# A change to a kernel

A Trainium2 kernel in Tile for eight cores. Each change is traced through the code before it is run; then its result is given, and at the end why.

## The inputs

From the reference program:

~~~python
kernel_name = 'mk_flamingo_gated_d1_seqx_r4_ce8df3'
~~~

The reference program's inputs, by name, type and shape, before any split over the cores:

~~~text
x: bfloat16 [4, 512, 512]
ctx_1024: bfloat16 [4, 512, 256]
g_xattn: bfloat16 [1]
g_ffn: bfloat16 [1]
L0_xattn_in_proj_w: bfloat16 [512, 256]
L0_xattn_conv_w: bfloat16 [512, 4]
L0_xattn_conv_b: bfloat16 [512]
L0_xattn_x_proj_w: bfloat16 [48, 512]
L0_xattn_dt_proj_w: bfloat16 [512, 16]
L0_xattn_dt_proj_b: bfloat16 [512]
L0_xattn_A_log: bfloat16 [512, 16]
L0_xattn_D: bfloat16 [512]
L0_ffn_gate_w: bfloat16 [16, 512]
L0_ffn_w13: bfloat16 [16, 704, 512]
L0_ffn_w2: bfloat16 [16, 512, 352]
L0_ffn_sw13: bfloat16 [1408, 512]
L0_ffn_sw2: bfloat16 [512, 704]
~~~

## The kernel

This version passes the check below.

~~~python
from concourse import mybir
import concourse.bass as bass
from concourse.masks import make_identity
from concourse.replica_groups import get_cc_xor_peer_info
F32 = mybir.dt.float32
BF = mybir.dt.bfloat16
I32 = mybir.dt.int32
ALU = mybir.AluOpType
AF = mybir.ActivationFunctionType
ET = mybir.EngineType
B2 = ("core_a", "core_b")
L = 128
NCH = 4
G = 8
EARLY = (8, 0, 1, 2, 3)
LATE = (4, 5, 6, 7)
ORDER = EARLY + LATE
def input_shard_spec():
    return {
        "x": (B2, None, None),
        "ctx_1024": (B2, None, None),
        "L0_xattn_dt_proj_w": ("hbm", None),
        "L0_xattn_dt_proj_b": ("hbm",),
        "L0_xattn_A_log": ("hbm", None),
        "L0_xattn_D": ("hbm",),
        "L0_ffn_w13": ("hbm", None, None),
        "L0_ffn_w2": ("hbm", None, None),
        "L0_ffn_sw2": (None, "hbm"),
    }
def kernel(tc, ins, outs):
    nc = tc.nc
    out = outs[0]
    pid = nc.partition_id()
    half = pid % 2
    own = half * 256
    oth = 256 - own
    sides = (own, oth)
    x = ins["x"]
    ctx = ins["ctx_1024"]
    w13 = ins["L0_ffn_w13"]
    w2 = ins["L0_ffn_w2"]
    sw13 = ins["L0_ffn_sw13"]
    sw2 = ins["L0_ffn_sw2"]
    inw = ins["L0_xattn_in_proj_w"]
    cwd = ins["L0_xattn_conv_w"]
    cbd = ins["L0_xattn_conv_b"]
    xpd = ins["L0_xattn_x_proj_w"]
    gw = ins["L0_ffn_gate_w"]
    ALL = [list(range(8))]
    def bcast(ap, shape):
        return ap.broadcast_to(shape)
    with tc.sbuf_pool(name="const", bufs=1) as cp, tc.sbuf_pool(name="work", bufs=2) as wp, tc.tile_pool(name="dram", bufs=1, space=bass.MemoryType.DRAM) as dp, tc.psum_pool(name="ps", bufs=1) as pb, tc.manual_schedule(engines={ET.PE, ET.DVE, ET.Activation, ET.Pool, ET.SP}):
        pro_cm = tc.sbuf_pool(name="pro", bufs=1)
        pro = pro_cm.__enter__()
        def s1tile(shape, dt):
            return pb.tile(shape, dt, name="s1", tag="s1", bufs=2)
        def gutile(shape, dt):
            return pb.tile(shape, dt, name="gu", tag="gu", bufs=4)
        cn = pro.tile([128, 4, 256], BF, name="cn")
        wn = pro.tile([128, 4, 256], BF, name="wn")
        cw = pro.tile([128, 4, 4], BF, name="cw")
        cbr = cp.tile([1, 2, 256], BF, name="cbr")
        xpn = pro.tile([48, 2, 256], BF, name="xpn")
        dtn = pro.tile([128, 2, 16], BF, name="dtn")
        dtT = cp.tile([17, 256], BF, name="dtT")
        Al = pro.tile([128, 2, 16], BF, name="Al")
        Dv = pro.tile([128, 2, 1], BF, name="Dv")
        gx = pro.tile([128, 2], BF, name="gx")
        xe = pro.tile([128, 2, 512], BF, name="xe")
        xtok = cp.tile([128, 4, 512], BF, name="xtok")
        gn = pro.tile([16, 512], BF, name="gn")
        nc.sync.dma_start(out=cn[:], in_=ctx[0, :, :].rearrange("(a p) d -> p a d", p=128))
        for i, o in enumerate(sides):
            nc.scalar.dma_start(out=wn[:, 2 * i:2 * i + 2, :], in_=inw[bass.ds(o, 256), :].rearrange("(a p) d -> p a d", p=128))
        for i, o in enumerate(sides):
            nc.gpsimd.dma_start(out=cw[:, 2 * i:2 * i + 2, :], in_=cwd[bass.ds(o, 256), :].rearrange("(a p) d -> p a d", p=128))
        nc.sync.dma_start(out=dtn[:], in_=ins["L0_xattn_dt_proj_w"][:, :].rearrange("(a p) r -> p a r", p=128))
        nc.sync.dma_start(out=Al[:], in_=ins["L0_xattn_A_log"][:, :].rearrange("(a p) r -> p a r", p=128))
        for i, o in enumerate(sides):
            nc.scalar.dma_start(out=cbr[:, i, :], in_=cbd[bass.ds(o, 256)].rearrange("(o e) -> o e", o=1))
        for i, o in enumerate(sides):
            nc.scalar.dma_start(out=xpn[:, i, :], in_=xpd[:, bass.ds(o, 256)])
        nc.sync.dma_start(out=dtT[16:17, :], in_=ins["L0_xattn_dt_proj_b"][:].rearrange("(o e) -> o e", o=1))
        nc.sync.dma_start(out=xe[:], in_=x[0, bass.ds(own, 256), :].rearrange("(a p) l -> p a l", p=128))
        nc.gpsimd.dma_start(out=gx[:, 0:1], in_=ins["g_xattn"][:].rearrange("(o e) -> o e", o=1).broadcast_to([128, 1]))
        nc.gpsimd.dma_start(out=gx[:, 1:2], in_=ins["g_ffn"][:].rearrange("(o e) -> o e", o=1).broadcast_to([128, 1]))
        nc.gpsimd.dma_start(out=Dv[:], in_=ins["L0_xattn_D"][:].rearrange("(a p o) -> p a o", p=128, o=1))
        W13 = [cp.tile([128, 4, 704], BF, name=f"w13_{e}") for e in range(9)]
        W2 = [cp.tile([128, 3, 512], BF, name=f"w2_{e}") for e in range(9)]
        def load_expert(e):
            if e < 8:
                nc.sync.dma_start_transpose(out=W13[e][:], in_=w13[e, :, :])
                s2 = w2[e, :, :]
            else:
                for i in range(2):
                    nc.sync.dma_start_transpose(out=W13[e][:, :, 352 * i:352 * i + 352], in_=sw13[bass.ds(half * 352 + 704 * i, 352), :])
                s2 = sw2[:, :]
            nc.sync.dma_start_transpose(out=W2[e][:, 0:2, :], in_=s2[:, 0:256])
            nc.sync.dma_start_transpose(out=W2[e][:, 2, :], in_=s2[:, 224:352])
        identf = pro.tile([128, 128], F32, name="identf")
        make_identity(nc, identf[:])
        ident = cp.tile([128, 128], BF, name="ident")
        nc.vector.tensor_copy(ident[:], identf[:])
        nc.gpsimd.dma_start(out=xtok[:], in_=x[0, :, :].rearrange("(a p) l -> p a l", p=128))
        nc.gpsimd.dma_start(out=gn[0:8, :], in_=gw[bass.ds(half * 8, 8), :])
        nc.gpsimd.dma_start(out=gn[8:16, :], in_=gw[bass.ds(8 - half * 8, 8), :])
        ones = cp.tile([128, 128], BF, name="ones")
        nc.vector.memset(ones[:], 1.0)
        onr = cp.tile([1, 256], BF, name="onr")
        nc.vector.memset(onr[:], 1.0)
        dta = cp.tile([17, 512], BF, name="dta")
        nc.vector.memset(dta[:], 1.0)
        xs = cp.tile([128, 4, 515], BF, name="xs")
        nc.vector.memset(xs[:, :, 0:3], 0.0)
        diag = cp.tile([128, 16, 128], BF, name="diag")
        diagD = cp.tile([128, 2, 128], BF, name="diagD")
        tg = cp.tile([128, 2], F32, name="tg")
        An = cp.tile([128, 2, 16], F32, name="An")
        hT = cp.tile([128, 2, 4, 128], BF, name="hT")
        hTf = hT[:].rearrange("p k a b -> p k (a b)")
        WT = cp.tile([128, 2, 4, 128], BF, name="WT")
        xpT = cp.tile([128, 4, 48], BF, name="xpT")
        gT = cp.tile([128, 4, 16], BF, name="gT")
        U = cp.tile([128, 4, 512], BF, name="U")
        sz = cp.tile([128, 2, 512], BF, name="sz")
        delta = cp.tile([128, 2, 512], F32, name="delta")
        du = cp.tile([128, 2, 512], BF, name="du")
        hlast = cp.tile([128, 2, 16], BF, name="hlast")
        dAs = cp.tile([128, 4, G, L], F32, name="dAs")
        fa = dAs[:].rearrange("p a g l -> p (a g l)").bitcast(BF).rearrange("p (u r f) -> p u r f", r=8, u=2)
        bcd = dp.tile([NCH, 32, L], BF, name="bcd")
        yfs = [cp.tile([128, 2, 256], BF, name=f"yf{c}") for c in range(NCH)]
        def ident_b(n):
            return ident[:].rearrange("p (o b) -> p o b", o=1).broadcast_to([128, n, 128])
        def rsqrt(v):
            ve = wp.tile([128, 1], F32, name="rq_ve")
            nc.vector.tensor_scalar(ve[:], v, 1e-5, None, ALU.add)
            y = wp.tile([128, 1], F32, name="rq_y")
            sh = wp.tile([128, 1], I32, name="rq_sh")
            nc.vector.tensor_scalar(sh[:], ve[:].bitcast(I32), 1, None, ALU.arith_shift_right)
            nc.vector.tensor_scalar(y[:].bitcast(I32), sh[:], -1.0, 1597463007.0, ALU.mult, ALU.add)
            a = wp.tile([128, 1], F32, name="rq_a")
            for _ in range(3):
                nc.vector.scalar_tensor_tensor(a[:], y[:], -0.5, y[:], ALU.mult, ALU.mult)
                nc.vector.tensor_tensor(a[:], a[:], ve[:], ALU.mult)
                nc.vector.scalar_tensor_tensor(y[:], a[:], 1.5, y[:], ALU.add, ALU.mult)
            return y
        def layernorm_stats(src):
            mv = wp.tile([128, 2], F32, name="mv")
            st = wp.tile([128, 6], F32, name="st")
            nc.vector.bn_stats(st[:], src)
            nc.vector.bn_aggr(mv[:], st[:])
            return mv, rsqrt(mv[:, 1:2])
        BC = {}
        ready = set()
        def load_bc(c):
            BC[c] = []
            for g in range(2):
                BCt = wp.tile([128, 2, G, L], BF, name="BC", bufs=4)
                nc.gpsimd.dma_start(out=BCt[:].rearrange("p s n l -> p s (n l)"), in_=bcd[c, :, :].rearrange("(o s n) l -> o s (n l)", o=1, s=2)[:, :, 1024 * g:1024 * g + 1024].broadcast_to([128, 2, 1024]))
                BC[c].append(BCt)
        def pre(cs, n, gs):
            for q in range(0, 4, gs):
                p1 = gutile([128, gs, n], F32)
                for j in range(gs):
                    for k in range(2):
                        nc.tensor.matmul(p1[:, j, :], WT[:, k, q + j, :], hTf[:, k, cs:cs + n], start=(k == 0), stop=(k == 1))
                nc.scalar.activation(xs[:, q:q + gs, 3 + cs:3 + cs + n], p1[:], AF.Copy)
                yield
                p2 = gutile([128, gs, n], F32)
                for j in range(gs):
                    eb = q + j
                    nc.tensor.matmul(p2[:, j, :], cbr[:, eb // 2, 128 * (eb % 2):128 * (eb % 2) + 128], onr[:, 0:n], start=True, stop=False)
                    for k in range(4):
                        nc.tensor.matmul(p2[:, j, :], diag[:, 4 * eb + k, :], xs[:, eb, cs + k:cs + k + n], start=False, stop=(k == 3))
                th = wp.tile([128, gs, n], F32, name="th", bufs=1)
                nc.scalar.activation(th[:], p2[:], AF.Tanh, scale=0.5)
                nc.vector.scalar_tensor_tensor(U[:, q:q + gs, cs:cs + n], th[:], 1.0, p2[:], ALU.add, ALU.mult)
                yield
            p3 = gutile([32, n], F32)
            for eb in range(4):
                nc.tensor.matmul(p3[:], xpT[:, eb, 16:48], U[:, eb, cs:cs + n], start=(eb == 0), stop=(eb == 3))
            p4 = gutile([16, n], F32)
            for eb in range(4):
                nc.tensor.matmul(p4[:], xpT[:, eb, 0:16], U[:, eb, cs:cs + n], start=(eb == 0), stop=(eb == 3))
            bc = wp.tile([32, n], BF, name="bc")
            nc.scalar.activation(bc[:], p3[:], AF.Copy)
            for c in range(cs // L, (cs + n) // L):
                nc.gpsimd.dma_start(out=bcd[c, :, :], in_=bc[:, c * L - cs:c * L - cs + L])
            nc.scalar.activation(dta[0:16, cs:cs + n], p4[:], AF.Copy)
            p5 = gutile([128, 2, n], F32)
            for eb in range(2):
                nc.tensor.matmul(p5[:, eb, :], dtT[:, 128 * eb:128 * eb + 128], dta[:, cs:cs + n], start=True, stop=True)
            t = wp.tile([128, 2, n], F32, name="sp", bufs=1)
            nc.scalar.activation(t[:], p5[:], AF.Abs)
            nc.scalar.activation(t[:], t[:], AF.Exp, scale=-1.0)
            nc.scalar.activation(t[:], t[:], AF.Ln, bias=1.0)
            yield
            nc.vector.scalar_tensor_tensor(delta[:, :, cs:cs + n], p5[:], 0.0, t[:], ALU.max, ALU.add)
            nc.vector.scalar_tensor_tensor(du[:, :, cs:cs + n], delta[:, :, cs:cs + n], 0.5, U[:, 0:2, cs:cs + n], ALU.mult, ALU.mult)
            ready.update(range(cs // L, (cs + n) // L))
            yield
        def exps(s, hf):
            c, g, eb = s // 4, s % 4 // 2, s % 2
            for j in range(4 * hf, 4 * hf + 4):
                n = g * G + j
                nc.scalar.activation(dAs[:, s % 4, j, :], delta[:, eb, c * L:c * L + L], AF.Exp, scale=An[:, eb, n:n + 1])
        def pair_allgather(cc, sem, dst, src):
            for arm in tc.SwitchCoreId([ET.Pool], n=128):
                r = arm.logical % 8
                for dx in (0, 1):
                    pi = get_cc_xor_peer_info(arm.logical, dx, node_id_4=arm.node_id_4)
                    ms = [e for e in range(16) if pi.peer_dma_mask >> e & 1]
                    take = ms[0:8] if dx == 0 else ms[-8:]
                    mask = sum(1 << e for e in take)
                    cc.remote_dma(dst[:, r % 2], src[:], remote_sem=sem, pid=pi.peer_pid, routing_id=pi.peer_routing_id, dma_engine_mask=mask)
            cc.wait_inc(sem, 16, acquire=[dst[:]])
        def scans():
            pend = []
            yp = {}
            def flush():
                for c, eb, hc, last in pend:
                    for j in range(4):
                        nc.tensor.matmul(yp[c][:, eb, :], ident[:], hc[:, j, :], start=False, stop=(last and j == 3), skip_group_check=True)
                pend.clear()
            def finish(c):
                cs = c * L
                yg = wp.tile([128, 2, L], BF, name="yg")
                nc.vector.scalar_tensor_tensor(yg[:], yp[c][:], tg[:, 0:1], sz[:, :, cs:cs + L], ALU.mult, ALU.mult)
                pt = s1tile([128, 2, 128], BF)
                for eb in range(2):
                    nc.tensor.transpose(pt[:, eb, :], yg[:, eb, :], ident[:])
                ys = wp.tile([128, 256], BF, name="ys")
                nc.scalar.activation(ys[:].rearrange("p (a b) -> p a b", a=2), pt[:], AF.Copy)
                with tc.collective(replica_groups=ALL, shared_outs=[yfs[c][:]], sems=1, alternate_barrier_sems=True) as cc:
                    pair_allgather(cc, cc.sems[0], yfs[c], ys)
            for s in range(4 * NCH):
                c, g, eb = s // 4, s % 4 // 2, s % 2
                cs = c * L
                if s % 4 == 0 and c > 0:
                    flush()
                db = wp.tile([128, G, L], BF, name="db")
                h = wp.tile([128, G, L], BF, name="h", bufs=3)
                for hf in range(2):
                    if s + 2 < 4 * NCH and (s + 2) // 4 in ready:
                        exps(s + 2, hf)
                    elif s + 2 < 4 * NCH:
                        late.append((s + 2, hf))
                    if hf == 0:
                        nc.vector.tensor_tensor(db[:], du[:, eb:eb + 1, cs:cs + L].broadcast_to([128, G, L]), BC[c][g][:, 0, :, :], ALU.mult)
                    for j in range(4 * hf, 4 * hf + 4):
                        n = g * G + j
                        init = 0.0 if c == 0 else hlast[:, eb, n:n + 1]
                        nc.vector.tensor_tensor_scan(h[:, j, :], dAs[:, s % 4, j, :], db[:, j, :], init, ALU.mult, ALU.add)
                    hx = 2 * (s % 4) + hf
                    hc = wp.tile([128, 4, L], BF, name="hc", bufs=4)
                    onv = (c > 0 and hx in (1, 2, 3)) or (c == NCH - 1 and hx == 7)
                    eng = nc.vector if onv else nc.gpsimd
                    eng.tensor_tensor(hc[:], h[:, 4 * hf:4 * hf + 4, :], BC[c][g][:, 1, 4 * hf:4 * hf + 4, :], ALU.mult)
                    if c > 0 and hx == 6 and c + 1 < NCH:
                        load_bc(c + 1)
                    if hf == 1 and c + 1 < NCH:
                        nc.gpsimd.tensor_copy(hlast[:, eb, g * G:g * G + G], h[:, :, L - 1])
                    if not (hx == 0 and c > 0):
                        flush()
                    if hx == 0:
                        if c > 0:
                            finish(c - 1)
                        yp[c] = pb.tile([128, 2, L], F32, name="yp")
                        for e2 in range(2):
                            nc.tensor.matmul(yp[c][:, e2, :], diagD[:, e2, :], U[:, e2, cs:cs + L], start=(e2 == 0), stop=False, skip_group_check=True)
                    pend.append((c, eb, hc, hx == 7))
                    yield
            flush()
            finish(NCH - 1)
            nc.gpsimd.memset(dAs[:], 0.0)
        late = []
        def moe(u, mp):
            yf = yfs[u]
            x1 = mp.tile([128, 512], F32, name="x1", bufs=2)
            nc.vector.tensor_tensor(x1[:], yf[:].rearrange("p a b -> p (a b)"), xtok[:, u, :], ALU.add)
            mv, rs = layernorm_stats(x1[:])
            hn = mp.tile([128, 512], BF, name="hn")
            nc.vector.tensor_scalar(hn[:], x1[:], mv[:, 0:1], rs[:], ALU.subtract, ALU.mult)
            pt = s1tile([128, 4, 128], BF)
            for k in range(4):
                nc.tensor.transpose(pt[:, k, :], hn[:, 128 * k:128 * k + 128], ident[:])
            hT2 = mp.tile([128, 4, L], BF, name="hT2")
            nc.scalar.activation(hT2[:], pt[:], AF.Copy)
            pl = s1tile([128, 16], F32)
            for k in range(4):
                nc.tensor.matmul(pl[:], hT2[:, k, :], gT[:, k, :], start=(k == 0), stop=(k == 3))
            xh = mp.tile([128, 512], F32, name="xh")
            nc.scalar.activation(xh[:], x1[:], AF.Copy, scale=0.5)
            t8 = mp.tile([128, 8], F32, name="t8")
            nc.vector.max(t8[:], pl[:])
            nm = mp.tile([128, 1], F32, name="nm")
            nc.vector.tensor_scalar(nm[:], t8[:, 0:1], -1.0, None, ALU.mult)
            ex = mp.tile([128, 16], F32, name="ex")
            Z = mp.tile([128, 1], F32, name="Z")
            nc.scalar.activation(ex[:], pl[:], AF.Exp, bias=nm[:], accum_out=Z[:])
            yield
            me = mp.tile([128, 16], F32, name="me")
            S = mp.tile([128, 1], F32, name="S")
            nc.vector.scalar_tensor_tensor(me[:], pl[:], t8[:, 5:6], ex[:], ALU.is_ge, ALU.mult, accum_out=S[:])
            rd = mp.tile([128, 1], F32, name="rd")
            nc.vector.scalar_tensor_tensor(rd[:], Z[:], 1e-20, S[:], ALU.mult, ALU.add)
            nc.vector.reciprocal(rd[:], rd[:])
            cm = mp.tile([128, 8], BF, name="cm")
            nc.vector.tensor_scalar(cm[:], me[:, 0:8], rd[:], None, ALU.mult)
            dg = mp.tile([128, 8, 128], BF, name="dg", bufs=1)
            nc.vector.tensor_tensor(dg[:], ident_b(8), cm[:].rearrange("p (a o) -> p a o", o=1).broadcast_to([128, 8, 128]), ALU.mult)
            cbc = mp.tile([128, 8, L], BF, name="cbc")
            for q in range(2):
                pc = s1tile([128, 4, 128], F32)
                nc.tensor.matmul(pc[:], ones[:], dg[:, 4 * q:4 * q + 4, :], start=True, stop=True)
                nc.scalar.activation(cbc[:, 4 * q:4 * q + 4, :], pc[:], AF.Copy)
            yield
            state = {}
            def second(idx):
                e, act = state.pop(idx)
                if idx == 0:
                    state["acc"] = pb.tile([128, 512], F32, name="acc")
                for k in range(3):
                    nc.tensor.matmul(state["acc"][:], act[:, k, :], W2[e][:, k, :], start=(idx == 0 and k == 0), stop=(idx == 8 and k == 2))
            for idx, e in enumerate(ORDER):
                pg = gutile([128, 3, L], F32)
                pu = gutile([128, 3, L], F32)
                for t, base in ((pg, 0), (pu, 352)):
                    for m, i0 in enumerate((0, 128, 224)):
                        for k in range(4):
                            nc.tensor.matmul(t[:, m, :], W13[e][:, k, base + i0:base + i0 + 128], hT2[:, k, :], start=(k == 0), stop=(k == 3))
                th = mp.tile([128, 3, L], BF, name="tht")
                nc.scalar.activation(th[:], pg[:], AF.Tanh, scale=0.5)
                us = mp.tile([128, 3, L], BF, name="us")
                nc.scalar.activation(us[:], pu[:], AF.Copy)
                s = mp.tile([128, 3, L], BF, name="s")
                nc.vector.scalar_tensor_tensor(s[:], th[:], 1.0, pg[:], ALU.add, ALU.mult)
                if e < 8:
                    nc.vector.tensor_tensor(s[:], s[:], cbc[:, e:e + 1, :].broadcast_to([128, 3, L]), ALU.mult)
                act = mp.tile([128, 3, L], BF, name="act")
                nc.vector.tensor_tensor(act[:], s[:], us[:], ALU.mult)
                state[idx] = (e, act)
                if idx > 0:
                    second(idx - 1)
                yield
            second(8)
            part = mp.tile([128, 512], BF, name="part", bufs=3)
            nc.vector.scalar_tensor_tensor(part[:], state["acc"][:], tg[:, 1:2], xh[:], ALU.mult, ALU.add)
            parts[u] = part
        parts = {}
        def send_to_root(cc, sem, dst, src):
            for arm in tc.SwitchCoreId([ET.Pool], n=128):
                r = arm.logical % 8
                base = arm.logical - r
                pi = get_cc_xor_peer_info(arm.logical, r, node_id_4=arm.node_id_4)
                cc.remote_dma(dst[:, r], src[:], remote_sem=sem, pid=pi.peer_pid, routing_id=pi.peer_routing_id, dma_engine_mask=pi.peer_dma_mask)
                if r == 0:
                    total = sum(get_cc_xor_peer_info(base + q, q, node_id_4=arm.node_id_4).peer_dma_mask.bit_count() for q in range(8))
                    cc.wait_inc(sem, total, acquire=[dst])
        def final(us, mp):
            with tc.collective(replica_groups=ALL, shared_outs=[fa[:, i] for i in range(len(us))], sems=len(us), alternate_barrier_sems=True) as cc:
                for i, u in enumerate(us):
                    send_to_root(cc, cc.sems[i], fa[:, i], parts[u])
            for i, u in enumerate(us):
                fo = mp.tile([128, 4, 512], BF, name="fo", bufs=1)
                pv = fa[:, i].rearrange("p (b h) f -> p b h f", h=2)
                nc.vector.tensor_tensor(fo[:], pv[:, :, 0, :], pv[:, :, 1, :], ALU.add)
                nc.sync.dma_start(out=out[:, u * L:u * L + L, :].rearrange("b p f -> p b f"), in_=fo[:])
        for k in range(2):
            t = gutile([128, 4, 128], BF)
            for lb in range(4):
                nc.tensor.transpose(t[:, lb, :], cn[:, lb, 128 * k:128 * k + 128], ident[:])
            nc.vector.tensor_copy(hT[:, k, :, :], t[:])
        for k in range(2):
            t = gutile([128, 4, 128], BF)
            for eb in range(4):
                nc.tensor.transpose(t[:, eb, :], wn[:, eb, 128 * k:128 * k + 128], ident[:])
            nc.scalar.activation(WT[:, k, :, :], t[:], AF.Copy)
        nc.vector.tensor_tensor(diag[:].rearrange("p (e k) b -> p e k b", k=4), ident[:].rearrange("p (o q b) -> p o q b", o=1, q=1).broadcast_to([128, 4, 4, 128]), cw[:].rearrange("p e (k o) -> p e k o", o=1).broadcast_to([128, 4, 4, 128]), ALU.mult)
        for e in EARLY:
            load_expert(e)
        pA = pre(0, 128, 4)
        next(pA)
        t = s1tile([128, 4, 48], BF)
        for k in range(4):
            nc.tensor.transpose(t[:, k, :], xpn[:, k // 2, 128 * (k % 2):128 * (k % 2) + 128], ident[0:48, 0:48])
        nc.vector.tensor_scalar(xpT[:], t[:], 0.5, None, ALU.mult)
        t = s1tile([16, 2, 128], BF)
        for k in range(2):
            nc.tensor.transpose(t[:, k, :], dtn[:, k, :], ident[:])
        nc.vector.tensor_copy(dtT[0:16, :].rearrange("p (a b) -> p a b", a=2), t[:])
        nc.scalar.activation(An[:], Al[:], AF.Exp)
        nc.vector.tensor_scalar(An[:], An[:], -1.0, None, ALU.mult)
        next(pA)
        next(pA)
        load_bc(0)
        next(pA)
        exps(0, 0)
        exps(0, 1)
        exps(1, 0)
        exps(1, 1)
        zs = []
        for eb in range(2):
            mv, rs = layernorm_stats(xe[:, eb, :])
            z = pro.tile([128, 512], F32, name="z", bufs=2)
            nc.vector.tensor_scalar(z[:], xe[:, eb, :], mv[:, 0:1], rs[:], ALU.subtract, ALU.mult)
            zs.append(z)
        Dvf = pro.tile([128, 2], F32, name="Dvf")
        nc.vector.tensor_scalar(Dvf[:], Dv[:, :, 0], 0.5, None, ALU.mult)
        for eb in range(2):
            nc.vector.tensor_scalar(diagD[:, eb, :], ident[:], Dvf[:, eb:eb + 1], None, ALU.mult)
        nc.scalar.activation(tg[:], gx[:], AF.Tanh)
        ths = []
        for eb in range(2):
            th = pro.tile([128, 512], BF, name="thz", bufs=2)
            nc.scalar.activation(th[:], zs[eb][:], AF.Tanh, scale=0.5)
            ths.append(th)
        S = scans()
        pB = pre(128, 128, 4)
        pC = pre(256, 256, 2)
        def catch_up():
            keep = []
            for s, hf in late:
                if s // 4 in ready:
                    exps(s, hf)
                else:
                    keep.append((s, hf))
            late[:] = keep
        next(S)
        nc.vector.tensor_scalar(tg[:], tg[:], 0.5, None, ALU.mult)
        for eb in range(2):
            nc.vector.scalar_tensor_tensor(sz[:, eb, :], ths[eb][:], 1.0, zs[eb][:], ALU.add, ALU.mult)
        t = s1tile([128, 4, 16], BF)
        for k in range(4):
            nc.tensor.transpose(t[:, k, :], gn[:, 128 * k:128 * k + 128], ident[0:16, 0:16])
        nc.scalar.activation(gT[:], t[:], AF.Copy)
        for _ in range(7):
            next(pB, None)
            catch_up()
            next(S)
        for _ in pB:
            pass
        load_bc(1)
        catch_up()
        for e in EARLY:
            nc.gpsimd.memset(W2[e][0:32, 2, :], 0.0)
        pro_cm.__exit__(None, None, None)
        with tc.sbuf_pool(name="moew", bufs=2) as mp:
            next(S)
            for e in LATE:
                load_expert(e)
            for _ in range(5):
                next(pC, None)
                catch_up()
                next(S)
            for e in LATE:
                nc.gpsimd.memset(W2[e][0:32, 2, :], 0.0)
            heads = {}
            def head(u):
                heads[u] = moe(u, mp)
                next(heads[u])
                return heads[u]
            head(0)
            next(heads[0])
            alive = True
            for u in range(NCH):
                for idx in range(9):
                    next(heads[u])
                    for _ in pC:
                        break
                    catch_up()
                    if alive:
                        alive = next(S, "end") != "end"
                    if idx == 5 and u + 1 < NCH:
                        head(u + 1)
                    if idx == 6 and u + 1 < NCH:
                        next(heads[u + 1])
                next(heads[u], None)
                if u == 2:
                    final((0, 1), mp)
            final((2, 3), mp)
~~~

## The check

Each version is built for the chip and then run in the instruction-level simulator with its race detector on. The run must end, and the outputs must be finite and agree with the reference within bounds. A version can fail by a data race, a semaphore race, a deadlock, NaN or inf, wrong values, a read of memory that it has not written, or a refusal by the build. The simulator fills memory that was never written with NaN and refuses most reads of bytes that still belong to an earlier tile. Tile gives a tile its slot at its first write; tiles of one tag take their slots in the order in which the code first writes them, while other ready work may be reordered; a deadlock over slots is found when the kernel is built.

## Change 1, to the kernel above

~~~diff
--- before.py
+++ after.py
@@ -56,6 +56,12 @@
             return pb.tile(shape, dt, name="s1", tag="s1", bufs=2)
         def gutile(shape, dt):
             return pb.tile(shape, dt, name="gu", tag="gu", bufs=4)
+        identf = pro.tile([128, 128], F32, name="identf")
+        make_identity(nc, identf[:])
+        ident = cp.tile([128, 128], BF, name="ident")
+        nc.vector.tensor_copy(ident[:], identf[:])
+        warm = pro.tile([128, 1], F32, name="warm")
+        nc.scalar.activation(warm[:], identf[:, 0:1], AF.Tanh)
         cn = pro.tile([128, 4, 256], BF, name="cn")
         wn = pro.tile([128, 4, 256], BF, name="wn")
         cw = pro.tile([128, 4, 4], BF, name="cw")
@@ -97,10 +103,6 @@
                 s2 = sw2[:, :]
             nc.sync.dma_start_transpose(out=W2[e][:, 0:2, :], in_=s2[:, 0:256])
             nc.sync.dma_start_transpose(out=W2[e][:, 2, :], in_=s2[:, 224:352])
-        identf = pro.tile([128, 128], F32, name="identf")
-        make_identity(nc, identf[:])
-        ident = cp.tile([128, 128], BF, name="ident")
-        nc.vector.tensor_copy(ident[:], identf[:])
         nc.gpsimd.dma_start(out=xtok[:], in_=x[0, :, :].rearrange("(a p) l -> p a l", p=128))
         nc.gpsimd.dma_start(out=gn[0:8, :], in_=gw[bass.ds(half * 8, 8), :])
         nc.gpsimd.dma_start(out=gn[8:16, :], in_=gw[bass.ds(8 - half * 8, 8), :])
@@ -132,33 +134,57 @@
         yfs = [cp.tile([128, 2, 256], BF, name=f"yf{c}") for c in range(NCH)]
         def ident_b(n):
             return ident[:].rearrange("p (o b) -> p o b", o=1).broadcast_to([128, n, 128])
-        def rsqrt(v):
-            ve = wp.tile([128, 1], F32, name="rq_ve")
-            nc.vector.tensor_scalar(ve[:], v, 1e-5, None, ALU.add)
-            y = wp.tile([128, 1], F32, name="rq_y")
-            sh = wp.tile([128, 1], I32, name="rq_sh")
-            nc.vector.tensor_scalar(sh[:], ve[:].bitcast(I32), 1, None, ALU.arith_shift_right)
-            nc.vector.tensor_scalar(y[:].bitcast(I32), sh[:], -1.0, 1597463007.0, ALU.mult, ALU.add)
-            a = wp.tile([128, 1], F32, name="rq_a")
+        def ln_stats_ops(srcs, res, pool):
+            n = len(srcs)
+            mv = pool.tile([128, n, 2], F32, name="mv")
+            sts = [pool.tile([128, 6], F32, name=f"st{i}") for i in range(n)]
+            ve = pool.tile([128, n], F32, name="rq_ve")
+            hv = pool.tile([128, n], F32, name="rq_hv")
+            sh = pool.tile([128, n], I32, name="rq_sh")
+            y = pool.tile([128, n], F32, name="rq_y")
+            a = pool.tile([128, n], F32, name="rq_a")
+            ops = []
+            for i in range(n):
+                ops.append(lambda i=i: nc.vector.bn_stats(sts[i][:], srcs[i]))
+            for i in range(n):
+                ops.append(lambda i=i: nc.vector.bn_aggr(mv[:, i, :], sts[i][:]))
+            ops.append(lambda: nc.vector.tensor_scalar(ve[:], mv[:, :, 1], 1e-5, None, ALU.add))
+            ops.append(lambda: nc.vector.tensor_scalar(sh[:], ve[:].bitcast(I32), 1, None, ALU.arith_shift_right))
+            ops.append(lambda: nc.vector.tensor_scalar(hv[:], ve[:], -0.5, None, ALU.mult))
+            ops.append(lambda: nc.vector.tensor_scalar(y[:].bitcast(I32), sh[:], -1.0, 1597463007.0, ALU.mult, ALU.add))
             for _ in range(3):
-                nc.vector.scalar_tensor_tensor(a[:], y[:], -0.5, y[:], ALU.mult, ALU.mult)
-                nc.vector.tensor_tensor(a[:], a[:], ve[:], ALU.mult)
-                nc.vector.scalar_tensor_tensor(y[:], a[:], 1.5, y[:], ALU.add, ALU.mult)
-            return y
-        def layernorm_stats(src):
-            mv = wp.tile([128, 2], F32, name="mv")
-            st = wp.tile([128, 6], F32, name="st")
-            nc.vector.bn_stats(st[:], src)
-            nc.vector.bn_aggr(mv[:], st[:])
-            return mv, rsqrt(mv[:, 1:2])
+                ops.append(lambda: nc.vector.tensor_tensor(a[:], y[:], y[:], ALU.mult))
+                ops.append(lambda: nc.vector.tensor_tensor(a[:], a[:], hv[:], ALU.mult))
+                ops.append(lambda: nc.vector.scalar_tensor_tensor(y[:], a[:], 1.5, y[:], ALU.add, ALU.mult))
+            res.append((mv, y))
+            return ops
         BC = {}
         ready = set()
+        bcs = {}
+        fill = []
+        def pop_fill(k=1):
+            for _ in range(k):
+                if fill:
+                    fill.pop(0)()
+        def bc_dma(c, g):
+            BCt = wp.tile([128, 2, G, L], BF, name="BC", bufs=4)
+            nc.gpsimd.dma_start(out=BCt[:].rearrange("p s n l -> p s (n l)"), in_=bcd[c, :, :].rearrange("(o s n) l -> o s (n l)", o=1, s=2)[:, :, 1024 * g:1024 * g + 1024].broadcast_to([128, 2, 1024]))
+            return BCt
+        def bc_pe(c, g):
+            BCt = wp.tile([128, 2, G, L], BF, name="BC", bufs=4)
+            for sd in range(2):
+                for q in range(2):
+                    p = gutile([128, 4, L], F32)
+                    for j in range(4):
+                        row = 16 * sd + g * G + 4 * q + j
+                        nc.tensor.matmul(p[:, j, :], ident[0:32, row:row + 1].broadcast_to([32, 128]), bcs[c][:, 0:L], start=True, stop=True)
+                    if sd == 0:
+                        nc.vector.tensor_copy(BCt[:, sd, 4 * q:4 * q + 4, :], p[:])
+                    else:
+                        nc.scalar.activation(BCt[:, sd, 4 * q:4 * q + 4, :], p[:], AF.Copy)
+            return BCt
         def load_bc(c):
-            BC[c] = []
-            for g in range(2):
-                BCt = wp.tile([128, 2, G, L], BF, name="BC", bufs=4)
-                nc.gpsimd.dma_start(out=BCt[:].rearrange("p s n l -> p s (n l)"), in_=bcd[c, :, :].rearrange("(o s n) l -> o s (n l)", o=1, s=2)[:, :, 1024 * g:1024 * g + 1024].broadcast_to([128, 2, 1024]))
-                BC[c].append(BCt)
+            BC[c] = [bc_dma(c, 0), bc_dma(c, 1)]
         def pre(cs, n, gs):
             for q in range(0, 4, gs):
                 p1 = gutile([128, gs, n], F32)
@@ -175,22 +201,25 @@
                         nc.tensor.matmul(p2[:, j, :], diag[:, 4 * eb + k, :], xs[:, eb, cs + k:cs + k + n], start=False, stop=(k == 3))
                 th = wp.tile([128, gs, n], F32, name="th", bufs=1)
                 nc.scalar.activation(th[:], p2[:], AF.Tanh, scale=0.5)
+                yield
                 nc.vector.scalar_tensor_tensor(U[:, q:q + gs, cs:cs + n], th[:], 1.0, p2[:], ALU.add, ALU.mult)
-                yield
+            yield
+            p4 = gutile([16, n], F32)
+            for eb in range(4):
+                nc.tensor.matmul(p4[:], xpT[:, eb, 0:16], U[:, eb, cs:cs + n], start=(eb == 0), stop=(eb == 3))
             p3 = gutile([32, n], F32)
             for eb in range(4):
                 nc.tensor.matmul(p3[:], xpT[:, eb, 16:48], U[:, eb, cs:cs + n], start=(eb == 0), stop=(eb == 3))
-            p4 = gutile([16, n], F32)
-            for eb in range(4):
-                nc.tensor.matmul(p4[:], xpT[:, eb, 0:16], U[:, eb, cs:cs + n], start=(eb == 0), stop=(eb == 3))
+            nc.scalar.activation(dta[0:16, cs:cs + n], p4[:], AF.Copy)
             bc = wp.tile([32, n], BF, name="bc")
             nc.scalar.activation(bc[:], p3[:], AF.Copy)
-            for c in range(cs // L, (cs + n) // L):
-                nc.gpsimd.dma_start(out=bcd[c, :, :], in_=bc[:, c * L - cs:c * L - cs + L])
-            nc.scalar.activation(dta[0:16, cs:cs + n], p4[:], AF.Copy)
+            bcs[cs // L] = bc
             p5 = gutile([128, 2, n], F32)
             for eb in range(2):
                 nc.tensor.matmul(p5[:, eb, :], dtT[:, 128 * eb:128 * eb + 128], dta[:, cs:cs + n], start=True, stop=True)
+            for c in range(cs // L, (cs + n) // L):
+                nc.gpsimd.dma_start(out=bcd[c, :, :], in_=bc[:, c * L - cs:c * L - cs + L])
+            yield
             t = wp.tile([128, 2, n], F32, name="sp", bufs=1)
             nc.scalar.activation(t[:], p5[:], AF.Abs)
             nc.scalar.activation(t[:], t[:], AF.Exp, scale=-1.0)
@@ -205,7 +234,7 @@
             for j in range(4 * hf, 4 * hf + 4):
                 n = g * G + j
                 nc.scalar.activation(dAs[:, s % 4, j, :], delta[:, eb, c * L:c * L + L], AF.Exp, scale=An[:, eb, n:n + 1])
-        def pair_allgather(cc, sem, dst, src):
+        def send_pair(cc, sem, dst, src):
             for arm in tc.SwitchCoreId([ET.Pool], n=128):
                 r = arm.logical % 8
                 for dx in (0, 1):
@@ -214,102 +243,126 @@
                     take = ms[0:8] if dx == 0 else ms[-8:]
                     mask = sum(1 << e for e in take)
                     cc.remote_dma(dst[:, r % 2], src[:], remote_sem=sem, pid=pi.peer_pid, routing_id=pi.peer_routing_id, dma_engine_mask=mask)
-            cc.wait_inc(sem, 16, acquire=[dst[:]])
         def scans():
             pend = []
             yp = {}
-            def flush():
-                for c, eb, hc, last in pend:
+            st = {}
+            def flush(keep=0):
+                while len(pend) > keep:
+                    c, eb, hc, last = pend.pop(0)
                     for j in range(4):
                         nc.tensor.matmul(yp[c][:, eb, :], ident[:], hc[:, j, :], start=False, stop=(last and j == 3), skip_group_check=True)
-                pend.clear()
-            def finish(c):
+            def open_exchange(c):
+                st["cm"] = tc.collective(replica_groups=ALL, shared_outs=[yfs[c][:]], sems=1, alternate_barrier_sems=True)
+                st["cc"] = st["cm"].__enter__()
+            def gate(c):
                 cs = c * L
-                yg = wp.tile([128, 2, L], BF, name="yg")
-                nc.vector.scalar_tensor_tensor(yg[:], yp[c][:], tg[:, 0:1], sz[:, :, cs:cs + L], ALU.mult, ALU.mult)
+                st["yg"] = wp.tile([128, 2, L], BF, name="yg")
+                nc.vector.scalar_tensor_tensor(st["yg"][:], yp[c][:], tg[:, 0:1], sz[:, :, cs:cs + L], ALU.mult, ALU.mult)
+            def send(c):
                 pt = s1tile([128, 2, 128], BF)
                 for eb in range(2):
-                    nc.tensor.transpose(pt[:, eb, :], yg[:, eb, :], ident[:])
+                    nc.tensor.transpose(pt[:, eb, :], st["yg"][:, eb, :], ident[:])
                 ys = wp.tile([128, 256], BF, name="ys")
                 nc.scalar.activation(ys[:].rearrange("p (a b) -> p a b", a=2), pt[:], AF.Copy)
-                with tc.collective(replica_groups=ALL, shared_outs=[yfs[c][:]], sems=1, alternate_barrier_sems=True) as cc:
-                    pair_allgather(cc, cc.sems[0], yfs[c], ys)
+                send_pair(st["cc"], st["cc"].sems[0], yfs[c], ys)
+            def close_exchange(c):
+                st["cc"].wait_inc(st["cc"].sems[0], 16, acquire=[yfs[c][:]])
+                st["cm"].__exit__(None, None, None)
+                if c == 0:
+                    for e in LATE:
+                        load_expert(e)
             for s in range(4 * NCH):
                 c, g, eb = s // 4, s % 4 // 2, s % 2
                 cs = c * L
-                if s % 4 == 0 and c > 0:
-                    flush()
                 db = wp.tile([128, G, L], BF, name="db")
                 h = wp.tile([128, G, L], BF, name="h", bufs=3)
                 for hf in range(2):
+                    hx = 2 * (s % 4) + hf
                     if s + 2 < 4 * NCH and (s + 2) // 4 in ready:
                         exps(s + 2, hf)
                     elif s + 2 < 4 * NCH:
                         late.append((s + 2, hf))
                     if hf == 0:
                         nc.vector.tensor_tensor(db[:], du[:, eb:eb + 1, cs:cs + L].broadcast_to([128, G, L]), BC[c][g][:, 0, :, :], ALU.mult)
+                    if hx == 1 and c > 0:
+                        send(c - 1)
                     for j in range(4 * hf, 4 * hf + 4):
                         n = g * G + j
                         init = 0.0 if c == 0 else hlast[:, eb, n:n + 1]
                         nc.vector.tensor_tensor_scan(h[:, j, :], dAs[:, s % 4, j, :], db[:, j, :], init, ALU.mult, ALU.add)
-                    hx = 2 * (s % 4) + hf
+                        pop_fill()
                     hc = wp.tile([128, 4, L], BF, name="hc", bufs=4)
-                    onv = (c > 0 and hx in (1, 2, 3)) or (c == NCH - 1 and hx == 7)
-                    eng = nc.vector if onv else nc.gpsimd
+                    eng = nc.vector if c == NCH - 1 and hx == 7 else nc.gpsimd
                     eng.tensor_tensor(hc[:], h[:, 4 * hf:4 * hf + 4, :], BC[c][g][:, 1, 4 * hf:4 * hf + 4, :], ALU.mult)
+                    if c > 0 and hx == 3:
+                        close_exchange(c - 1)
+                    if hx == 6:
+                        open_exchange(c)
                     if c > 0 and hx == 6 and c + 1 < NCH:
                         load_bc(c + 1)
                     if hf == 1 and c + 1 < NCH:
                         nc.gpsimd.tensor_copy(hlast[:, eb, g * G:g * G + G], h[:, :, L - 1])
-                    if not (hx == 0 and c > 0):
-                        flush()
+                    pend.append((c, eb, hc, hx == 7))
                     if hx == 0:
+                        flush(1)
                         if c > 0:
-                            finish(c - 1)
+                            gate(c - 1)
                         yp[c] = pb.tile([128, 2, L], F32, name="yp")
                         for e2 in range(2):
                             nc.tensor.matmul(yp[c][:, e2, :], diagD[:, e2, :], U[:, e2, cs:cs + L], start=(e2 == 0), stop=False, skip_group_check=True)
-                    pend.append((c, eb, hc, hx == 7))
+                    else:
+                        flush(2)
                     yield
             flush()
-            finish(NCH - 1)
+            gate(NCH - 1)
+            send(NCH - 1)
+            close_exchange(NCH - 1)
             nc.gpsimd.memset(dAs[:], 0.0)
         late = []
         def moe(u, mp):
             yf = yfs[u]
             x1 = mp.tile([128, 512], F32, name="x1", bufs=2)
-            nc.vector.tensor_tensor(x1[:], yf[:].rearrange("p a b -> p (a b)"), xtok[:, u, :], ALU.add)
-            mv, rs = layernorm_stats(x1[:])
             hn = mp.tile([128, 512], BF, name="hn")
-            nc.vector.tensor_scalar(hn[:], x1[:], mv[:, 0:1], rs[:], ALU.subtract, ALU.mult)
+            res = []
+            ops = ln_stats_ops([x1[:]], res, mp)
+            (mv, rs), = res
+            fill.append(lambda: nc.vector.tensor_tensor(x1[:], yf[:].rearrange("p a b -> p (a b)"), xtok[:, u, :], ALU.add))
+            fill.extend(ops)
+            fill.append(lambda: nc.vector.tensor_scalar(hn[:], x1[:], mv[:, 0, 0:1], rs[:], ALU.subtract, ALU.mult))
+            yield
+            pop_fill(99)
             pt = s1tile([128, 4, 128], BF)
             for k in range(4):
                 nc.tensor.transpose(pt[:, k, :], hn[:, 128 * k:128 * k + 128], ident[:])
             hT2 = mp.tile([128, 4, L], BF, name="hT2")
             nc.scalar.activation(hT2[:], pt[:], AF.Copy)
+            xh = mp.tile([128, 512], F32, name="xh")
+            nc.scalar.activation(xh[:], x1[:], AF.Copy, scale=0.5)
+            yield
             pl = s1tile([128, 16], F32)
             for k in range(4):
                 nc.tensor.matmul(pl[:], hT2[:, k, :], gT[:, k, :], start=(k == 0), stop=(k == 3))
-            xh = mp.tile([128, 512], F32, name="xh")
-            nc.scalar.activation(xh[:], x1[:], AF.Copy, scale=0.5)
             t8 = mp.tile([128, 8], F32, name="t8")
-            nc.vector.max(t8[:], pl[:])
             nm = mp.tile([128, 1], F32, name="nm")
-            nc.vector.tensor_scalar(nm[:], t8[:, 0:1], -1.0, None, ALU.mult)
             ex = mp.tile([128, 16], F32, name="ex")
             Z = mp.tile([128, 1], F32, name="Z")
+            nc.vector.max(t8[:], pl[:])
+            nc.vector.tensor_scalar(nm[:], t8[:, 0:1], -1.0, None, ALU.mult)
             nc.scalar.activation(ex[:], pl[:], AF.Exp, bias=nm[:], accum_out=Z[:])
             yield
             me = mp.tile([128, 16], F32, name="me")
             S = mp.tile([128, 1], F32, name="S")
-            nc.vector.scalar_tensor_tensor(me[:], pl[:], t8[:, 5:6], ex[:], ALU.is_ge, ALU.mult, accum_out=S[:])
             rd = mp.tile([128, 1], F32, name="rd")
-            nc.vector.scalar_tensor_tensor(rd[:], Z[:], 1e-20, S[:], ALU.mult, ALU.add)
-            nc.vector.reciprocal(rd[:], rd[:])
             cm = mp.tile([128, 8], BF, name="cm")
-            nc.vector.tensor_scalar(cm[:], me[:, 0:8], rd[:], None, ALU.mult)
             dg = mp.tile([128, 8, 128], BF, name="dg", bufs=1)
-            nc.vector.tensor_tensor(dg[:], ident_b(8), cm[:].rearrange("p (a o) -> p a o", o=1).broadcast_to([128, 8, 128]), ALU.mult)
+            fill.append(lambda: nc.vector.scalar_tensor_tensor(me[:], pl[:], t8[:, 5:6], ex[:], ALU.is_ge, ALU.mult, accum_out=S[:]))
+            fill.append(lambda: nc.vector.scalar_tensor_tensor(rd[:], Z[:], 1e-20, S[:], ALU.mult, ALU.add))
+            fill.append(lambda: nc.vector.reciprocal(rd[:], rd[:]))
+            fill.append(lambda: nc.vector.tensor_scalar(cm[:], me[:, 0:8], rd[:], None, ALU.mult))
+            fill.append(lambda: nc.vector.tensor_tensor(dg[:], ident_b(8), cm[:].rearrange("p (a o) -> p a o", o=1).broadcast_to([128, 8, 128]), ALU.mult))
+            yield
+            pop_fill(99)
             cbc = mp.tile([128, 8, L], BF, name="cbc")
             for q in range(2):
                 pc = s1tile([128, 4, 128], F32)
@@ -367,19 +420,26 @@
                 pv = fa[:, i].rearrange("p (b h) f -> p b h f", h=2)
                 nc.vector.tensor_tensor(fo[:], pv[:, :, 0, :], pv[:, :, 1, :], ALU.add)
                 nc.sync.dma_start(out=out[:, u * L:u * L + L, :].rearrange("b p f -> p b f"), in_=fo[:])
+        for e in EARLY:
+            load_expert(e)
         for k in range(2):
             t = gutile([128, 4, 128], BF)
             for lb in range(4):
                 nc.tensor.transpose(t[:, lb, :], cn[:, lb, 128 * k:128 * k + 128], ident[:])
-            nc.vector.tensor_copy(hT[:, k, :, :], t[:])
+            if k == 0:
+                nc.vector.tensor_copy(hT[:, k, :, :], t[:])
+            else:
+                nc.scalar.activation(hT[:, k, :, :], t[:], AF.Copy)
         for k in range(2):
             t = gutile([128, 4, 128], BF)
             for eb in range(4):
                 nc.tensor.transpose(t[:, eb, :], wn[:, eb, 128 * k:128 * k + 128], ident[:])
-            nc.scalar.activation(WT[:, k, :, :], t[:], AF.Copy)
-        nc.vector.tensor_tensor(diag[:].rearrange("p (e k) b -> p e k b", k=4), ident[:].rearrange("p (o q b) -> p o q b", o=1, q=1).broadcast_to([128, 4, 4, 128]), cw[:].rearrange("p e (k o) -> p e k o", o=1).broadcast_to([128, 4, 4, 128]), ALU.mult)
-        for e in EARLY:
-            load_expert(e)
+            if k == 0:
+                nc.vector.tensor_copy(WT[:, k, :, :], t[:])
+            else:
+                nc.scalar.activation(WT[:, k, :, :], t[:], AF.Copy)
+        for eb in range(4):
+            nc.vector.tensor_tensor(diag[:, 4 * eb:4 * eb + 4, :], ident_b(4), cw[:, eb, :].rearrange("p (k o) -> p k o", o=1).broadcast_to([128, 4, 128]), ALU.mult)
         pA = pre(0, 128, 4)
         next(pA)
         t = s1tile([128, 4, 48], BF)
@@ -393,29 +453,30 @@
         nc.scalar.activation(An[:], Al[:], AF.Exp)
         nc.vector.tensor_scalar(An[:], An[:], -1.0, None, ALU.mult)
         next(pA)
+        nc.scalar.activation(tg[:], gx[:], AF.Tanh)
         next(pA)
-        load_bc(0)
+        res = []
+        for op in ln_stats_ops([xe[:, 0, :], xe[:, 1, :]], res, pro):
+            op()
+        next(pA)
+        BC[0] = [bc_pe(0, 0), bc_dma(0, 1)]
+        next(pA)
+        (mvz, rsz), = res
+        zs = []
+        for eb in range(2):
+            z = pro.tile([128, 512], F32, name="z", bufs=2)
+            nc.vector.tensor_scalar(z[:], xe[:, eb, :], mvz[:, eb, 0:1], rsz[:, eb:eb + 1], ALU.subtract, ALU.mult)
+            zs.append(z)
         next(pA)
         exps(0, 0)
         exps(0, 1)
         exps(1, 0)
         exps(1, 1)
-        zs = []
-        for eb in range(2):
-            mv, rs = layernorm_stats(xe[:, eb, :])
-            z = pro.tile([128, 512], F32, name="z", bufs=2)
-            nc.vector.tensor_scalar(z[:], xe[:, eb, :], mv[:, 0:1], rs[:], ALU.subtract, ALU.mult)
-            zs.append(z)
         Dvf = pro.tile([128, 2], F32, name="Dvf")
         nc.vector.tensor_scalar(Dvf[:], Dv[:, :, 0], 0.5, None, ALU.mult)
         for eb in range(2):
             nc.vector.tensor_scalar(diagD[:, eb, :], ident[:], Dvf[:, eb:eb + 1], None, ALU.mult)
-        nc.scalar.activation(tg[:], gx[:], AF.Tanh)
         ths = []
-        for eb in range(2):
-            th = pro.tile([128, 512], BF, name="thz", bufs=2)
-            nc.scalar.activation(th[:], zs[eb][:], AF.Tanh, scale=0.5)
-            ths.append(th)
         S = scans()
         pB = pre(128, 128, 4)
         pC = pre(256, 256, 2)
@@ -427,55 +488,55 @@
                 else:
                     keep.append((s, hf))
             late[:] = keep
-        next(S)
         nc.vector.tensor_scalar(tg[:], tg[:], 0.5, None, ALU.mult)
-        for eb in range(2):
-            nc.vector.scalar_tensor_tensor(sz[:, eb, :], ths[eb][:], 1.0, zs[eb][:], ALU.add, ALU.mult)
         t = s1tile([128, 4, 16], BF)
         for k in range(4):
             nc.tensor.transpose(t[:, k, :], gn[:, 128 * k:128 * k + 128], ident[0:16, 0:16])
         nc.scalar.activation(gT[:], t[:], AF.Copy)
-        for _ in range(7):
+        for i in range(8):
             next(pB, None)
+            if i == 2:
+                for eb in range(2):
+                    th = pro.tile([128, 512], BF, name="thz", bufs=2)
+                    nc.scalar.activation(th[:], zs[eb][:], AF.Tanh, scale=0.5)
+                    ths.append(th)
+            if i == 4:
+                for eb in range(2):
+                    nc.vector.scalar_tensor_tensor(sz[:, eb, :], ths[eb][:], 1.0, zs[eb][:], ALU.add, ALU.mult)
+            if i == 5:
+                load_bc(1)
             catch_up()
             next(S)
-        for _ in pB:
-            pass
-        load_bc(1)
-        catch_up()
         for e in EARLY:
             nc.gpsimd.memset(W2[e][0:32, 2, :], 0.0)
         pro_cm.__exit__(None, None, None)
         with tc.sbuf_pool(name="moew", bufs=2) as mp:
-            next(S)
-            for e in LATE:
-                load_expert(e)
-            for _ in range(5):
+            heads = {}
+            for i in range(8):
                 next(pC, None)
                 catch_up()
+                if i == 4:
+                    heads[0] = moe(0, mp)
+                if i >= 4:
+                    next(heads[0])
                 next(S)
             for e in LATE:
                 nc.gpsimd.memset(W2[e][0:32, 2, :], 0.0)
-            heads = {}
-            def head(u):
-                heads[u] = moe(u, mp)
-                next(heads[u])
-                return heads[u]
-            head(0)
             next(heads[0])
             alive = True
             for u in range(NCH):
                 for idx in range(9):
                     next(heads[u])
-                    for _ in pC:
-                        break
+                    if idx == 3 and u + 1 < NCH:
+                        heads[u + 1] = moe(u + 1, mp)
+                    if 3 <= idx <= 7 and u + 1 < NCH:
+                        next(heads[u + 1], None)
+                        if not alive:
+                            pop_fill(99)
+                    next(pC, None)
                     catch_up()
                     if alive:
                         alive = next(S, "end") != "end"
-                    if idx == 5 and u + 1 < NCH:
-                        head(u + 1)
-                    if idx == 6 and u + 1 < NCH:
-                        next(heads[u + 1])
                 next(heads[u], None)
                 if u == 2:
                     final((0, 1), mp)
~~~

### Trace

1. The diff, in order.
- `identf`/`ident` move up, and `warm` [128,1] with a Tanh is new.
- `rsqrt`/`layernorm_stats` become `ln_stats_ops`, a list of deferred DVE ops. A `fill` queue and `pop_fill` are added.
- `bc_pe` builds BC through PE and two `gu` tiles per side. `bcs` keeps `bc`.
- `pre` gains yields, p4 precedes p3, and the `bcd` DMA moves after p5.
- `pair_allgather` becomes `send_pair`, without its `wait_inc`.
- `scans` splits `finish` into `open_exchange`, `gate`, `send` and `close_exchange`. `flush` keeps up to two entries, `pop_fill()` follows each scan, and LATE loads move into `close_exchange(0)`.
- `moe` becomes five head stages with deferred ops.
- The prologue and driver loops are re-timed.

2. `warm` reads `identf[:, 0:1]`, which `make_identity` wrote shortly before. It lies in `pro` and is never read. It closes.

3. `ln_stats_ops`: each `mv[:, i, :]` is written by `bn_aggr` before `ve` reads `mv[:, :, 1]`, and `hv` is written before the loop. The arithmetic `a = y*y*(-0.5*ve)` equals the old product. In the prologue the ops run at once on two columns, and z reads `mvz[:, eb, 0:1]` and `rsz[:, eb:eb + 1]`. That matches.

4. `pre` by hand for `pA` (gs=4, one trip of q): yield 1 after xs, 2 after th, 3 after U, 4 after `bcd`, 5 after Ln, 6 after delta. The prologue calls `next(pA)` six times. `BC[0] = [bc_pe(0, 0), bc_dma(0, 1)]` follows the fourth, when `bcs[0]` and `bcd[0]` are written. `exps(0, 0)` follows the sixth. The order holds.

5. `bc_pe`: a stationary operand `ident[0:32, row:row+1]` broadcast to 128 columns selects row `row` of `bcs[c]`. Row = 16*sd + 8*g + 4*q + j has a maximum of 23 for g=0, within 32. Each `p` is 4*128 fp32 = 2 KiB, one bank. The evacuations by DVE and ACT write BF into SBUF, which is legal. It closes.

6. `pB` needs six steps: i=0..5. At i=5 `load_bc(1)` follows the delta step, and `bcd[1]` was written at i=3. `late` gains (4,0) at hx=4, and `catch_up` at i=5 issues it, before chunk 1 scans. For `pC` (gs=2) the yields are 4+1+1+1+1 = 8, so chunks 2 and 3 are ready at i=7. `load_bc(2)` falls at chunk 1 hx=6, i=6, after `bcd` at i=5. All in order.

7. PSUM: s1 2 + gu 4 + yp 1 + acc 1 = 8 banks, unchanged. At hx=0, `flush(1)` empties chunk c-1, `gate` reads yp, and then the new yp is written. Up to two pending plus current entries fit `hc` bufs=4. The last entry of a chunk carries `stop`. Nothing is lost.

8. The exchange: open at hx=6 of chunk c, `gate` at hx=0 of c+1, `send` at hx=1, and `close_exchange` at hx=3. Only the line `st["cc"].wait_inc(st["cc"].sems[0], 16, acquire=[yfs[c][:]])` covers the peer's half of `yfs[c]`. Each close comes before the next open at hx=6, so collectives do not nest. LATE loads come after the close of exchange 0.

9. Question: does every `moe` read `yfs[u]` after that wait? The reader is the first `fill` entry, `tensor_tensor(x1[:], yf[:]..., xtok...)`. Step count of S: the first loop gives 8 (chunk 0, hx 0..7) and the second gives 8 (chunk 1). For u=0, idx=0..7 are chunk 2 hx 0..7 and idx=8 is chunk 3 hx 0.
- `moe(0)`: starts at i=4, chunk 1 hx=4. `close_exchange(0)` ran at hx=3 in the previous trip. Ordered.
- `moe(1)`: starts at u=0, idx=3. `next(heads[1])` appends the x1 add, and in the same trip `next(S)` runs chunk 2 hx=3. `fill` was empty, because the fifth stage of head 0 ran `pop_fill(99)`.
- Inside that S step the loop `for j in range(4 * hf, 4 * hf + 4)` does a scan and `pop_fill()`. After j=4 the x1 add of `yfs[1]` is issued on DVE. j=5 pops `bn_stats`, j=6 `bn_aggr`, and j=7 the `ve` add. Only then come `hc` and `if c > 0 and hx == 3: close_exchange(c - 1)` with c-1 = 1.
- `moe(2)`: u=1 idx=0 is chunk 3 hx=1, so hx=3 is idx=2 and the head starts at idx=3. Ordered.
- `moe(3)`: u=2, after S has ended. Ordered.

10. The u=1 case followed further. The x1 add precedes the acquire in program order, so an edge from the wait to it cannot be drawn. The wait sits on Pool, and the add is on DVE. Program order does place this core's own `remote_dma` calls (hx=1) before the add, but those sends deliver one half here and one to the peer. The half at the other index of `dst[:, r % 2]` is written by the peer core's DMA. Its arrival is announced only by the semaphore counted to 16. The Trainium skill's DMA page states that landed data is known only when the full completion count has arrived; here nothing on DVE looks at that count before the read. The two accesses to `yfs[1]` are therefore unordered on every schedule.

11. What appears first? The send at hx=1 needs the transpose, an ACT copy and a remote DMA, and the add comes roughly two groups of scans later. The same skill page gives about 2 µs fixed cost per DMA, so the bytes may or may not be there. If they are not, the add would be an unwritten-memory failure; if they are, values could even be right. If they are there, the race detector sees a read and a remote write without an order.

12. Remaining places. `pl` (s1) is taken at head stage 3 and read by the stage 4 entries. Stage 5 flushes these before allocating `pc`, and for u=1 no `send` falls between. `thz` and `z` are consumed at i=2 and i=4, before `pro` exits. EARLY memsets of `W2` still follow their loads, and LATE memsets follow the second loop, past the close of exchange 0. Nothing found there.

13. Forecast: the operand and slot checks close, but the x1 add for u=1 is placed one statement group ahead of the acquire of `yfs[1]`. An unordered access between the peer's remote write and the local read is expected first. An unwritten read is the nearest alternative, if the data is late.

Verdict before the run: it fails with a data race (chance of passing: 8 in 100).

### Result

The version read memory that it had not written, or went out of bounds.

~~~text
concourse.bass_interp.WorkerFailure: Worker process crashed during simulation: 1 (exit code 1), 2 (exit code 1), 3 (exit code 1), 4 (exit code 1), 5 (exit code 1), 6 (exit code 1), 7 (exit code 1), 8 (exit code 1)
Worker 1 raised RuntimeError: Attempt to read data for sbuf tensor yf1_200 (id: 59) accessed memory that's uninitialized
(The other workers' errors are in this exception's `raised`, and on stderr.)
~~~

## Trying a fix

Steps 9 to 11 found it: `yf1_200` in Worker 1's line is `yfs[1]`, whose add `pop_fill()` issues before `close_exchange(1)` in the same step. The announcement must precede the hx=3 scans; moving the close there keeps the head's timing. The other three heads already follow theirs.

~~~diff
--- before.py
+++ after.py
@@ -288,4 +288,6 @@
                     if hx == 1 and c > 0:
                         send(c - 1)
+                    if c > 0 and hx == 3:
+                        close_exchange(c - 1)
                     for j in range(4 * hf, 4 * hf + 4):
                         n = g * G + j
@@ -296,6 +298,4 @@
                     eng = nc.vector if c == NCH - 1 and hx == 7 else nc.gpsimd
                     eng.tensor_tensor(hc[:], h[:, 4 * hf:4 * hf + 4, :], BC[c][g][:, 1, 4 * hf:4 * hf + 4, :], ALU.mult)
-                    if c > 0 and hx == 3:
-                        close_exchange(c - 1)
                     if hx == 6:
                         open_exchange(c)
~~~

The count of 16 is now declared before any queued reader of `yfs[1]`, so the add waits for the peer's half. That wait holds DVE before three scans, but the sends were issued at hx=1 and need none of those scans, so no cycle forms. Slots and space totals stay the same. The LATE loads move four scans earlier, still between exchanges 0 and 1. A second fault in the later heads or in `final` remains possible. Chance of passing: 86 in 100.

The patched version passed the check.

The pass confirms the new order of wait and add; the patched version was not run on a chip. It cures the fault and undoes no part of the change, but DVE may now stand at the add before three scans. "must precede the hx=3 scans" is too strong: the add follows the first of those scans. "before any queued reader" is false: `next(heads[1])` queues the add before the close, which precedes only its issue.

## Why change 1 failed

The rule that decides is a settled fact about the tools: by default `wait_inc` holds no engine, and this core's later accesses to the acquired buffer wait for the count. An add issued earlier in program order gets no wait. Before the change, `finish` sent and announced the count in one step, ahead of each head that reads `yfs[u]`. A chip would be harmed too: the DMA page says data has landed only at the full count, so the early add could read stale bytes.

The trace in hindsight. Steps 9 and 10 found the cause; step 13 ranked the outcome wrongly. Step 10's "The wait sits on Pool" is false: by default `wait_inc` executes nothing on any engine, so what decides is whether the access comes after it in program order. Step 11 left the landing open ("may or may not be there") and step 13 chose the race. The printed code does not settle the timing: `send(1)` at hx=1 must pass a transpose, an ACT copy and a DMA with about 2 µs fixed cost, while the add stands behind nine scans on DVE. The run showed that the read came first. The check's text lists a read of memory that the version has not written as a failure in itself, and that read stopped the run.

Step 10 treats the peer's half alone as the trouble, yet this core's own half also arrives by a remote DMA. Step 8's "covers the peer's half" is narrow likewise: `acquire=[yfs[c][:]]` covers the whole tile.

Step 6's (4,0) at hx=4 and step 9's trip counts recount correctly. The run of the patched version showed no second fault.

To carry over. When a receive is split into send and a later `wait_inc` with `acquire=`, count the generator steps to see that every deferred read of the buffer is issued after it; if the read can run before the first delivery, expect an unwritten read ahead of a race report.
